# A change to a kernel

A Trainium2 kernel in raw Bass. Each change is traced through the code before it is run; then its result is given, and at the end why.

## The inputs

From the reference program:

~~~python
kernel_name = 'mk_early_fusion_d1_tok_img768_r4_5f6175'
~~~

The reference program's inputs, by name, type and shape:

~~~text
x: float32 [16, 224, 224, 3]
txt: float32 [16, 128, 192]
L0_tok_W: float32 [3840, 192]
L0_tok_b: float32 [192]
L0_attn_in_proj_w: float32 [16, 768, 192]
L0_attn_conv_w: float32 [16, 384, 1, 4]
L0_attn_conv_b: float32 [16, 384]
L0_attn_x_proj_w: float32 [16, 80, 384]
L0_attn_dt_proj_w: float32 [16, 384, 48]
L0_attn_dt_proj_b: float32 [16, 384]
L0_attn_A_log: float32 [16, 384, 16]
L0_attn_D: float32 [16, 384]
L0_attn_out_proj_w: float32 [16, 192, 384]
L0_attn_norm_w: float32 [16, 192]
L0_attn_final_norm_w: float32 [192]
L0_ffn_gate_weight: float32 [16, 192]
L0_ffn_Wg: float32 [16, 768, 192]
L0_ffn_Wu: float32 [16, 768, 192]
L0_ffn_Wd: float32 [16, 192, 768]
L0_ffn_Ws_g: float32 [384, 192]
L0_ffn_Ws_u: float32 [384, 192]
L0_ffn_Ws_d: float32 [192, 384]
~~~

## The kernel

This version passes the check below. Parts that the changes do not touch are left out, as marked.

~~~python
from contextlib import ExitStack
import numpy as np
import concourse.bass as bass
from concourse import mybir
ALU = mybir.AluOpType
ACT = mybir.ActivationFunctionType
F32 = mybir.dt.float32
BF16 = mybir.dt.bfloat16
F16 = mybir.dt.float16
I32 = mybir.dt.int32
U32 = mybir.dt.uint32
B = 16
# ... lines 13 to 17 left out
L = PATCHES + TXT
T = B * L
H = 192
HC = H // 2
I, N, R, KC, NL = 384, 16, 48, 4, 16
IT = I // 128
XROWS = 112
RB = R + 1
NQ = 4
# ... lines 27 to 33 stand in the diff
CAP = -(-T // E_N * 2)
FE, FS = 768, 384
EF, SF = FE // 128, FS // 128
CH = 8
CW = T // CH
TS = 108
TPL = L // TS
TPC = CW // TS
SL = CAP // TS
assert CAP == CW == TPC * TS and L == TPL * TS and CAP == SL * TS and CAP == 2 * L
BIAS = 32
def wait(eng, s, value):
    if not isinstance(value, int) or value > 0:
        eng.wait_ge(s, value)
# ... lines 48 to 53 left out
def reached(eng, s, count):
    if not isinstance(count, int) or count > 0:
        eng.wait_ge(s, count + BIAS)
def raise_counts(eng, *sems):
    for s in sems:
        eng.sem_inc(s, BIAS)
def embed(nc, cst, x_T, ins, raw_tables):
    patches, tok_w, tok_b, text, sel_raw, A_all = (
# ... lines 62 to 87 left out
    with ExitStack() as ctx:
        def sb(name, shape, dt=F32):
            return ctx.enter_context(nc.sbuf_tensor(name, shape, dt))
        def sem(name):
            return ctx.enter_context(nc.semaphore(name))
        w = sb("tok_w5", [HC, 5, 8, H])
# ... lines 94 to 100 stand in the diff
        s_x = [sem("s_x0"), sem("s_x1")]
        s_v = sem("s_v")
        s_mm = sem("s_mm")
        s_ev = sem("s_ev")
        s_cst = sem("s_cst")
        s_tab = sem("s_tab")
        with nc.Block() as block:
            @block.sync
            def _(sp):
                sp.dma_start(w[:, :, :, :].rearrange("p k c d -> p (k c d)"), tok_w).then_inc(s_w, 16)
                sp.dma_start(bias[:, :], tok_b).then_inc(s_w, 16)
                for i, (r, c, at, n, image) in enumerate(chunks):
                    wait(sp, s_mm, 2 * (i - 1))
# ... lines 114 to 140 left out
            def _(pe):
                pe.wait_ge(s_v, 20)
                for i, (r, c, at, n, image) in enumerate(chunks):
                    pe.wait_ge(s_x[i % 2], 16 * (i // 2 + 1))
                    for half in range(2):
                        wait(pe, s_ev, 2 * i + half - 3)
                        for kc in range(8):
# ... lines 148 to 150 left out
                            mm = pe.matmul(acc[:, 2 * (i % 2) + half, 0:n],
                                           wv[:, kc, edge_h + 2 * edge_w, half * HC:(half + 1) * HC],
                                           x_in[i % 2][:, kc, 0:n], start=(kc == 0), stop=(kc == 7))
                        mm.then_inc(s_mm, 1)
# ... lines 155 to 165 stand in the diff
                act.wait_ge(s_w, 32)
                for i, (r, c, at, n, image) in enumerate(chunks):
                    for half in range(2):
                        act.wait_ge(s_mm, 2 * i + half + 1)
                        out, shape = place(half, r, c, image)
                        src = acc[:, 2 * (i % 2) + half, 0:n]
                        if "r" in shape:
                            src = src.rearrange("p (b r c) -> p b r c", **shape)
                        elif "b" in shape:
                            src = src.rearrange("p (b c) -> p b c", **shape)
                        act.activation(out, src, ACT.Identity, bias=bias[:, half:half + 1]).then_inc(s_ev, 1)
def first_norm(nc, cst, x_T, h_rows):
    with ExitStack() as ctx:
        sq = ctx.enter_context(nc.sbuf_tensor("ln_sq", [HC, 2, L], F32))
        rs = ctx.enter_context(nc.sbuf_tensor("ln_rs", [HC, L], F32))
        ps = ctx.enter_context(nc.psum_tensor("ln_ps", [HC, 2, BANK], F32))
# ... lines 182 to 184 left out
        s_sq = ctx.enter_context(nc.semaphore("s_ln_squares"))
# ... lines 186 to 188 left out
        ones96 = cst["ones96"]
        with nc.Block() as block:
# ... lines 191 to 202 left out
            def _(pe):
                def step(b, centre=True, scale=True):
                    if centre:
                        after(pe, s_cen, 2 * b + 2)
                        for half in range(2):
                            mm = pe.matmul(ps[:, 0, 0:L], ones96[:, :], x_T[:, half, tokens(b + 1)],
                                           start=(half == 0), stop=(half == 1))
                        mm.then_inc(s_mean, 1)
                    if scale:
                        pe.wait_ge(s_sq, b + 1)
                        after(pe, s_rs, 2 * b)
                        for half in range(2):
                            mm = pe.matmul(ps[:, 1, 0:L], ones96[:, :], sq[:, half, :], start=(half == 0), stop=(half == 1))
# ... lines 216 to 219 left out
            def _(dve):
                def step(b, centre=True, scale=True):
# ... lines 222 to 227 left out
                    if scale:
                        after(dve, s_rs, 2 * b + 2)
                        for half in range(2):
                            dve.tensor_tensor(x_T[:, half, tokens(b)], x_T[:, half, tokens(b)], rs[:, :],
                                              ALU.mult).then_inc(s_out, 1)
# ... lines 233 to 236 left out
            def _(act):
                start_counts(act, s_rs)
                with act.Fori(0, B) as b:
# ... lines 240 to 242 left out
                    act.activation(sq[:, :, :], x_T[:, :, c], ACT.Square).then_inc(s_sq, 1)
                    after(act, s_var, b + 1)
                    after(act, s_out, 2 * b)
                    act.activation(rs[:, :], ps[:, 1, 0:L], ACT.Ln, bias=cst["eps"][0:HC, 0:1], scale=1.0 / H).then_inc(s_rs, 1)
                    after(act, s_rs, 2 * b + 1)
# ... lines 248 to 256 stand in the diff
        def sem(name):
            return ctx.enter_context(nc.semaphore(name))
        w_u = sb("w_u", [HC, 2, I])
# ... lines 260 to 265 left out
        A_cur = sb("A_cur", [128, IT * N])
        cb_cur = sb("cb_cur", [128, IT])
        nw_cur = sb("nw_cur", [HC, 2])
        A_all, cb_all, nw_all = params
# ... lines 270 to 272 left out
        u_raw = sb("u_raw", [128, IT, KC - 1 + L])
        u_pre = sb("u_pre", [128, IT, L])
        u_act = [sb(f"u_act{i}", [128, IT, L]) for i in range(2)]
# ... lines 276 to 294 stand in the diff
        y_ps = ps[:, 4:6, 0:YW]
        c_ps = ps[:, 6, 0:L]
        pj = ps[:, 7, 0:L]
        s_free = sem("s_free")
        s_exp = sem("s_exp")
        s_dbu = sem("s_dbu")
        s_scan = sem("s_scan")
        s_cbc = sem("s_cbc")
        s_prod = sem("s_prod")
        s_sum = sem("s_sum")
        s_skip = sem("s_skip")
        s_gate = sem("s_gate")
        s_out = sem("s_out")
        s_oev = sem("s_oev")
        s_sq = sem("s_sq")
        s_ss = sem("s_ss")
        s_lnss = sem("s_lnss")
        s_rstd = sem("s_rstd")
# ... lines 313 to 318 left out
        s_ua = sem("s_ua")
        s_xp = sem("s_xp")
        s_xpev = sem("s_xpev")
        s_dtp = sem("s_dtp")
        s_dtev = sem("s_dtev")
# ... lines 324 to 333 stand in the diff
        s_pA = sem("s_pA")
        s_pB = sem("s_pB")
# ... lines 336 to 341 stand in the diff
                                              sem("s_wd"))
        def cols(unit):
            if isinstance(unit, int):
                return slice(unit % B * L, unit % B * L + L)
            return bass.ds(unit % B * L, L)
        def layer(unit):
            return (unit if not isinstance(unit, int) else max(unit, 0)) // B
# ... lines 349 to 367 stand in the diff
            it, half, lo, hi = SKIPS[i]
            if i == 0:
                reached(pe, s_ua, u + 1)
                wait(pe, s_wd, 16 * (layer(u) + 1))
            at = half * YW + lo - it * L
            mm = pe.matmul(y_ps[:, half, lo:hi], w_d[:, it, :], u_act[par][:, it, at:at + hi - lo],
                           start=False, stop=False)
            if i == len(SKIPS) - 1:
                mm.then_inc(s_skip, 1)
        def te_z(pe, p, par, it):
            if it == 0:
                wait(pe, s_wz, 16 * (layer(p) + 1))
# ... lines 380 to 382 left out
            for c in range(2):
                mm = pe.matmul(pj, w_z[:, c, it * 128:it * 128 + 128], x_norm[par][:, c, :],
                               start=(c == 0), stop=(c == 1))
            mm.then_inc(s_z, 1)
        def te_out(pe, u, half, lone=False):
# ... lines 388 to 397 left out
            for it in range(IT):
                mm = pe.matmul(pj[0:HC, :], w_o[:, it, half * HC:(half + 1) * HC], y_gated[:, it, :],
                               start=False, stop=(it == IT - 1))
            mm.then_inc(s_out, 1)
        def te_u(pe, k, par, it, scan, b1):
# ... lines 403 to 413 left out
            for c in range(2):
                mm = pe.matmul(pj, w_u[:, c, it * 128:it * 128 + 128], x_norm[par][:, c, :],
                               start=(c == 0), stop=(c == 1))
            mm.then_inc(s_u, 1)
        def te_conv(pe, k, it):
# ... lines 419 to 423 left out
            for tap in range(KC):
                mm = pe.matmul(pj, w_cv[:, it * KC + tap, :], u_raw[:, it, tap:tap + L],
                               start=(tap == 0), stop=(tap == KC - 1))
            mm.then_inc(s_cv, 1)
        def te_ss(pe, j, b1):
# ... lines 429 to 433 left out
            for c in range(2):
                mm = pe.matmul(pj[0:HC, :], ones96[:, :], sq[:, c, :], start=(c == 0), stop=(c == 1))
            mm.then_inc(s_ss, 1)
        def te_xp(pe, k, par):
            reached(pe, s_cvev, 3 * k + 3)
            reached(pe, s_ua, k + 1)
            wait(pe, s_wx, 32 * (layer(k) + 1))
            for it in range(IT):
                mm = pe.matmul(pj[0:XROWS, :], w_x[:, it, :], u_act[par][:, it, :], start=(it == 0), stop=(it == IT - 1))
            mm.then_inc(s_xp, 1)
        def te_dt(pe, k, it):
            if it == 0:
                reached(pe, s_xpev, k + 1)
            else:
                reached(pe, s_dtev, 3 * k + it)
            pe.matmul(pj, w_dt[:, it * 128:it * 128 + 128], xp_rows[0:RB, :], start=True, stop=True).then_inc(s_dtp, 1)
# ... lines 450 to 468 stand in the diff
                    te_u(pe, k, par, n - 6, scan, b1)
                if n in (9, 10, 11) and a1:
                    te_conv(pe, k, n - 9)
                if n == 12 and a1:
# ... lines 473 to 486 stand in the diff
            act.copy(A_cur[:, :], pick(A_all, IT * N, u)).then_inc(s_pA, 1)
        def se_copy_cb(act, k):
            reached(act, s_cvev, 3 * k)
            act.copy(cb_cur[:, :], pick(cb_all, IT, k)).then_inc(s_pB, 1)
        def se_copy_nw(act, j):
            reached(act, s_xw, j)
            act.copy(nw_cur[:, :], pick(nw_all, 2, j)).then_inc(s_pN, 1)
        def se_z(act, p, it):
# ... lines 495 to 497 left out
            act.copy(z_pre[:, it, :], pj).then_inc(s_zev, 1)
        def se_out(act, u, half):
            reached(act, s_out, 2 * u + half + 1)
            act.sem_inc(s_held, 1)
# ... lines 502 to 522 left out
        def se_sq(act, j):
            reached(act, s_ss, j)
            act.sem_inc(s_held, 1)
            act.activation(sq[:, :, :], x_T[:, :, cols(j)], ACT.Square).then_inc(s_sq, 1)
        def se_log_ss(act, j):
            reached(act, s_ss, j + 1)
            reached(act, s_xn, j)
            act.activation(rstd[:, :], pj[0:HC, :], ACT.Ln, bias=cst["eps"][0:HC, 0:1], scale=1.0 / H).then_inc(s_lnss, 1)
        def se_rstd(act, j):
            reached(act, s_lnss, j + 1)
            act.activation(rstd[:, :], rstd[:, :], ACT.Exp, scale=-0.5).then_inc(s_rstd, 1)
        def se_weighted_x(act, j, par):
            reached(act, s_pN, j + 1)
            reached(act, s_z, 3 * (j - 1))
            act.sem_inc(s_held, 1)
            for c in range(2):
                ins = act.activation(x_norm[par][:, c, :], x_T[:, c, cols(j)], ACT.Copy, scale=nw_cur[:, c:c + 1])
# ... lines 540 to 573 stand in the diff
            if scan:
# ... lines 575 to 581 stand in the diff
                    se_softplus(act, p, 0)
                if n == 2:
                    act.preload_act_table_set(LOG_SET)
                    if b1:
                        se_softplus(act, p, 1)
                    se_log_ss(act, j)
                    act.preload_act_table_set(MAIN_SET)
                if n == 3:
                    se_rstd(act, j)
# ... lines 591 to 601 stand in the diff
                    se_weighted_x(act, j, other)
                if n in (6, 7) and scan:
                    se_out(act, u, n - 6)
                if n in (8, 9, 10) and a1:
# ... lines 606 to 608 left out
                if n in (11, 12, 13) and a1:
                    se_conv(act, k, n - 11)
                if n == 13 and a1:
                    se_silu(act, k, par, b1)
                if n == 14 and a1:
# ... lines 614 to 651 stand in the diff
            other = 1 - par
            for n in range(N):
# ... lines 654 to 675 stand in the diff
            pool.tensor_tensor(x_norm[par][:, :, :], x_norm[par][:, :, :],
                               rstd[:, :].unsqueeze(1).broadcast_to([HC, 2, L]), ALU.mult).then_inc(s_xn, 1)
# ... lines 678 to 703 stand in the diff
        def sp_store_b(sp, k, par):
            reached(sp, s_xpev, k + 1)
# ... lines 706 to 725 stand in the diff
            sp.dma_start(w_u[:, :, :].rearrange("p a b -> p (a b)"), at(weights["u"], HC, la)).then_inc(s_wu, 16)
        def load_wc(sp, la):
            sp.dma_start(w_cv[:, :, :].rearrange("p a b -> p (a b)"), at(weights["cv"], 128, la)).then_inc(s_wc, 16)
        def load_wd(sp, la):
            sp.dma_start(w_d[:, :, :].rearrange("p a b -> p (a b)"), at(weights["d"], 128, la)).then_inc(s_wd, 16)
        def load_wx(sp, la):
            sp.dma_start(w_x[:, :, :].rearrange("p a b -> p (a b)"), at(weights["x"], 128, la)).then_inc(s_wx, 16)
            sp.dma_start(w_dt[:, :], at(weights["dt"], RB, la)).then_inc(s_wx, 16)
        def load_wz(sp, la):
            sp.dma_start(w_z[:, :, :].rearrange("p a b -> p (a b)"), at(weights["z"], HC, la)).then_inc(s_wz, 16)
        def load_wo(sp, la):
            sp.dma_start(w_o[:, :, :].rearrange("p a b -> p (a b)"), at(weights["o"], 128, la)).then_inc(s_wo, 16)
# ... lines 738 to 746 left out
        with nc.Block() as block:
            @block.sync
            def _(sp):
# ... lines 750 to 756 left out
                with sp.Fori(0, NL) as la:
# ... lines 758 to 776 left out
                    def reload_z(q):
                        if q == 0:
                            reached(sp, s_z, 3 * (first + B))
                            sp.sem_inc(s_go, 1)
                            load_wz(sp, (la + 1) % NL)
                    def reload_d(q):
                        if q == 1:
                            reached(sp, s_skip, first + B)
                            sp.sem_inc(s_go, 1)
                            load_wd(sp, (la + 1) % NL)
                    sync_step(sp, first, 0, reload=reload_o)
# ... lines 788 to 790 left out
                            sync_step(sp, first + 2 * pair + par, par)
                    sync_step(sp, first + B - 4, 0)
                    sync_step(sp, first + B - 3, 1, reload=reload_u)
# ... lines 794 to 801 stand in the diff
                sp.wait_ge(s_wz, 16 * (NL + 1))
                sp.wait_ge(s_wd, 16 * (NL + 1))
                sp.wait_ge(s_wo, 16 * (NL + 1))
            @block.tensor
            def _(pe):
# ... lines 807 to 813 stand in the diff
                te_out(pe, UNITS, 0, lone=True)
                te_out(pe, UNITS, 1, lone=True)
# ... lines 816 to 822 stand in the diff
                all_units(scalar_step, act)
                se_dt(act, UNITS + 1, 1)
                se_dt(act, UNITS + 1, 2)
                se_out(act, UNITS, 0)
# ... lines 827 to 839 stand in the diff
                all_units(vector_step, dve)
                ve_product(dve, UNITS, -1)
                ve_gate(dve, UNITS, (UNITS - 1) % 2)
# ... lines 843 to 850 stand in the diff
                pool.memset(u_raw[:, :, 0:KC - 1], 0.0).then_inc(s_free, 1)
                pool.wait_ge(s_free, FREED)
                all_units(gpsimd_step, pool)
def shared_expert(nc, cst, x_T, h_rows, ins, n_rows, score_rows, out):
    ident, ones96 = cst["ident"], cst["ones96"]
    with ExitStack() as ctx:
        def sb(name, shape, dt=F32):
            return ctx.enter_context(nc.sbuf_tensor(name, shape, dt))
        def sem(name):
            return ctx.enter_context(nc.semaphore(name))
# ... lines 861 to 877 left out
        ps = ctx.enter_context(nc.psum_tensor("f_ps", [128, 8, BANK], F32))
# ... lines 879 to 883 left out
        s_sum = sem("f_sum")
        s_ln = sem("f_ln")
        s_sq = sem("f_sqd")
# ... lines 887 to 899 left out
        s_go = sem("f_go")
# ... lines 901 to 909 left out
        with nc.Block() as block:
# ... lines 911 to 943 left out
            def _(pe):
                def total(src, ready, count):
                    after(pe, ready, count)
                    for c in range(2):
                        mm = pe.matmul(p_sum, ones96[:, :], src[:, c, :], start=(c == 0), stop=(c == 1))
                    mm.then_inc(s_sum, 1)
                def gate_up(b, i, it):
                    after(pe, s_act, 6 * b + 2 * it)
                    j = (i + it) % 2
                    for w, p in ((w_g, p_g[j]), (w_u, p_u[j])):
                        for c in range(2):
                            mm = pe.matmul(p, w[:, c, it * 128:(it + 1) * 128], nrm[i][:, c, :],
# ... lines 956 to 1089 left out
def choose_tokens(nc, cst, ins, score_rows, index, weight):
    ident = cst["ident"]
    with ExitStack() as ctx:
        def sb(name, shape, dt=F32):
            return ctx.enter_context(nc.sbuf_tensor(name, shape, dt))
        def sem(name):
            return ctx.enter_context(nc.semaphore(name))
        same = sb("c_same", [128, 128])
        before = sb("c_before", [128, 128])
# ... lines 1099 to 1122 left out
        ps = ctx.enter_context(nc.psum_tensor("c_ps", [128, 8, BANK], F32))
# ... lines 1124 to 1130 left out
        s_sp = sem("c_split")
# ... lines 1132 to 1261 left out
def experts(nc, cst, ins, n_rows, index, weight, out):
    ident = cst["ident"]
    with ExitStack() as ctx:
        def sb(name, shape, dt=F32):
            return ctx.enter_context(nc.sbuf_tensor(name, shape, dt))
        def sem(name):
            return ctx.enter_context(nc.semaphore(name))
# ... lines 1269 to 1273 left out
        rows = [sb(f"e_rows{i}", [TS, SL, H]) for i in range(2)]
# ... lines 1275 to 1279 left out
        ps = ctx.enter_context(nc.psum_tensor("e_ps", [128, 8, BANK], F32))
# ... lines 1281 to 1293 left out
        s_go = sem("e_go")
# ... lines 1295 to 1299 left out
        with nc.Block() as block:
# ... lines 1301 to 1347 left out
            def _(pe):
                def turn(e, i, pair):
                    pe.wait_ge(s_row[i], 16 * SL * (pair + 1))
                    for t in range(SL):
                        after(pe, s_x, SL * e + t)
                        for c in range(2):
                            mm = pe.transpose(ps[0:HC, t % 2, c * TS:(c + 1) * TS], rows[i][:, t, c * HC:(c + 1) * HC],
                                              ident[0:TS, 0:TS])
                        mm.then_inc(s_tr, 1)
                def body(e, i, pair):
# ... lines 1358 to 1360 left out
                    for r in range(GU):
                        f, half = r // 2, r % 2
                        after(pe, s_act, GU * e + r)
                        for w, bank in ((w_g, 2), (w_u, 4)):
                            for c in range(2):
                                mm = pe.matmul(ps[:, bank + half, 0:L], w[i][:, c, f * 128:(f + 1) * 128],
# ... lines 1367 to 1369 left out
                    for t in range(SL):
                        after(pe, s_y, SL * e + t - 1 + SL)
                        for f in range(EF):
                            mm = pe.matmul(ps[0:TS, 6 + t % 2, 0:H], av[:, f, t * TS:(t + 1) * TS], w_d[i][:, f, :],
# ... lines 1374 to 1400 left out
            def _(dve):
                def body(e, i, pair):
                    for r in range(GU):
# ... lines 1404 to 1411 left out
                        dve.tensor_tensor(av[:, f, half * L:(half + 1) * L], gg[r % 2][:, :], ps[:, 4 + half, 0:L],
                                          ALU.mult).then_inc(s_act, 1)
                    dve.wait_ge(s_ix, 2 * e + 2)
                    after(dve, s_old, e)
                    for t in range(SL):
                        after(dve, s_dn, SL * e + t + 1 + SL)
                        dve.tensor_scalar(y[i][:, t, :], ps[0:TS, 6 + t % 2, 0:H], wt[i][:, t:t + 1], 0.5,
                                          ALU.mult, ALU.mult).then_inc(s_y, 1)
                start_counts(dve, s_act, s_gg, s_y)
                dve.sem_inc(s_act, 1)
                dve.sem_inc(s_gg, 1)
                dve.sem_inc(s_y, SL)
                pairs(dve, body)
# ... lines 1425 to 1430 stand in the diff
        def sb(name, shape, dt=F32):
# ... lines 1432 to 1438 stand in the diff
            x_T = stream.enter_context(nc.sbuf_tensor("x_T", [HC, 2, T], F32))
            with ExitStack() as scoped:
                tables = {name: scoped.enter_context(nc.sbuf_tensor("tab" + name, [rows, NL * width], F32))
                          for name, rows, width in (("A", 128, IT * N), ("cb", 128, IT), ("nw", HC, 2))}
# ... lines 1443 to 1449 stand in the diff
        choose_tokens(nc, cst, ins, score_rows, index, weight)
        experts(nc, cst, ins, n_rows, index, weight, out)
def halves(w):
    *lead, _, n = w.shape
    return np.moveaxis(w.reshape(*lead, 2, HC, n), -3, -2).reshape(*lead, HC, 2 * n)
def lay_out(a):
    x = a["x"].reshape(B, G, 2, HP, G, 2, HP, C_IN).transpose(2, 5, 3, 6, 7, 0, 1, 4)
# ... lines 1457 to 1461 left out
    patches = np.concatenate([p.reshape(HC, 8, -1) for p in parts], axis=2)
    tok_w = a["L0_tok_W"].reshape(2, HP, 2, HP, 5, C_IN, H).transpose(4, 0, 2, 1, 3, 5, 6)
    tok_w = tok_w.reshape(5, 8, HC, H).transpose(2, 0, 1, 3).reshape(HC, 5 * 8 * H)
    text = a["txt"].transpose(2, 0, 1).reshape(2, HC, B, TXT)
# ... lines 1466 to 1472 stand in the diff
        rows = np.arange(128)
        tiles[:, rows, :, :, rows] = w.reshape(NL, IT, 128, k).transpose(2, 0, 1, 3)
        return tiles
    in_T = a["L0_attn_in_proj_w"].transpose(0, 2, 1)
    xp = a["L0_attn_x_proj_w"]
    xp_pad = np.zeros((NL, XROWS, I), xp.dtype)
    xp_pad[:, 0:R], xp_pad[:, 64:64 + N], xp_pad[:, 96:96 + N] = xp[:, 0:R], xp[:, R + N:], xp[:, R:R + N]
    def k_tiles(w):
# ... lines 1481 to 1489 stand in the diff
    number = np.stack([token // 64, token % 64], axis=3).astype(f32).reshape(TS, TPC * 128 * 2)
    comb = np.array([[64, 0], [1, 0], [0, 1], [0, 1], [0, 1]], f32)
    return {
        "patches": patches, "tok_w": tok_w, "tok_b": a["L0_tok_b"].reshape(2, HC).T, "text": text,
        "tab_A": tab_A, "tab_cb": channels(a["L0_attn_conv_b"][:, :, None]),
        "tab_nw": a["L0_attn_norm_w"].reshape(NL, 2, HC).transpose(2, 0, 1).reshape(HC, NL * 2),
# ... lines 1496 to 1499 left out
        "w_dt": np.concatenate([a["L0_attn_dt_proj_w"].transpose(0, 2, 1), a["L0_attn_dt_proj_b"][:, None, :]],
                               axis=1).reshape(NL * RB, I),
        "w_o": k_tiles(a["L0_attn_out_proj_w"].transpose(0, 2, 1)).reshape(NL * 128, IT * H),
        "fw": a["L0_attn_final_norm_w"].reshape(2, HC).T,
        "w_gate": halves(a["L0_ffn_gate_weight"].T),
        "ws_g": halves(a["L0_ffn_Ws_g"].T), "ws_u": halves(a["L0_ffn_Ws_u"].T), "ws_d": k_tiles(a["L0_ffn_Ws_d"].T),
# ... lines 1506 to 1512 stand in the diff
    }
def kernel(**inputs):
    import concourse.bacc as bacc
    from concourse.bass_utils import run_bass_kernel_spmd
    nc = bacc.Bacc("TRN2", target_bir_lowering=False, num_devices=1)
    arrays = {k: np.ascontiguousarray(v) for k, v in lay_out({k: np.asarray(v) for k, v in inputs.items()}).items()}
    ins = {k: nc.dram_tensor("in_" + k, v.shape, mybir.dt.from_np(v.dtype), kind="ExternalInput").ap()
# ... lines 1520 to 1524 left out
~~~

## The check

Each version is built for the chip and then run in the instruction-level simulator with its race detector on. The run must end, and the outputs must be finite and agree with the reference within bounds. A version can fail by a data race, a semaphore race, a deadlock, NaN or inf, wrong values, a read of memory that it has not written, or a refusal by the build. The simulator fills memory that was never written with NaN and refuses most reads of bytes that still belong to an earlier tile.

## Change 1, to the kernel above

~~~diff
--- before.py
+++ after.py
@@ -27,7 +27,9 @@
 UNITS = B * NL
 BANK = 512
 YW = IT * L // 2
-RING = 4
+NR = 4
+RING = 8
+DRING = 4
 EPS = 1e-5
 HALF_ULP = 2.0 ** -24
 E_N = 16
@@ -94,7 +96,6 @@
         wv = sb("tok_wv", [HC, 8, 4, H])
         bias = sb("tok_bias", [HC, 2])
         x_in = [sb(f"patch_in{i}", [HC, 8, NX]) for i in range(2)]
-        sel_f = sb("sel_f", [80, N * 128])
         acc = ctx.enter_context(nc.psum_tensor("tok_acc", [HC, 4, BANK], F32))
         s_w = sem("s_tokw")
         s_txt = sem("s_txt")
@@ -155,11 +156,11 @@
             @block.scalar
             def _(act):
                 act.dma_start(cst["ident"][:, :], ins["ident"]).then_inc(s_cst, 16)
-                act.dma_start(sel_f[:, :], sel_raw).then_inc(s_cst, 16)
+                act.dma_start(cst["sel_c"][64:80, :, :].rearrange("p q m -> p (q m)"), sel_raw).then_inc(s_cst, 16)
+                act.dma_start(cst["fold"][:, :], ins["fold"]).then_inc(s_cst, 16)
                 for name in ("A", "cb", "nw"):
                     act.dma_start(raw_tables[name][:, :], ins["tab_" + name]).then_inc(s_cst, 16)
-                act.wait_ge(s_cst, 80)
-                act.copy(cst["sel_c"][:, :, :].rearrange("p n m -> p (n m)"), sel_f[:, :])
+                act.wait_ge(s_cst, 96)
                 act.activation(A_all[:, :], A_all[:, :], ACT.Exp).then_inc(s_tab, 1)
                 act.wait_ge(s_tab, 1)
                 act.mul(A_all[:, :], A_all[:, :], -1.0)
@@ -248,9 +249,9 @@
                     act.activation(rs[:, :], rs[:, :], ACT.Exp, scale=-0.5).then_inc(s_rs, 1)
 MAIN_SET = "exp_and_others"
 LOG_SET = "natural_log"
-FREED = 2 + RING + 2 + 1 + 1 + RING + 2 + 1 + 1
-def run_layers(nc, cst, x_T, params, weights, b_rows):
-    ident, ones96, sel_c = cst["ident"], cst["ones96"], cst["sel_c"]
+FREED = 2 + RING + 1 + 1 + 2 + 1 + 1
+def run_layers(nc, cst, x_T, params, weights, b_rows, dt_rows, dtu_rows):
+    ident, ones96, sel_c, fold = cst["ident"], cst["ones96"], cst["sel_c"], cst["fold"]
     with ExitStack() as ctx:
         def sb(name, shape, dt=F32):
             return ctx.enter_context(nc.sbuf_tensor(name, shape, dt))
@@ -276,19 +277,17 @@
         z_pre = sb("z_pre", [128, IT, L])
         z_act = [sb(f"z_act{i}", [128, IT, L]) for i in range(2)]
         xp_rows = sb("xp_rows", [XROWS, L])
-        dt_pos = sb("dt_pos", [128, IT, L])
         exp_x = sb("exp_x", [128, IT, L])
-        log_w = sb("log_w", [128, IT, L])
         one_e = sb("one_e", [128, IT, L])
-        c_rest = sb("c_rest", [48, L])
-        c_split = [sb(f"c_split{i}", [80, L], BF16) for i in range(2)]
-        dt = [sb(f"dt{i}", [128, IT, L]) for i in range(2)]
-        dtu = [sb(f"dtu{i}", [128, IT, L]) for i in range(2)]
+        c_rows = [sb(f"c_rows{i}", [80, L]) for i in range(2)]
+        dt = sb("dt", [128, IT, L])
+        dtu = sb("dtu", [128, IT, L])
+        dt_rep = sb("dt_rep", [128, NR, IT, L])
+        dtu_rep = sb("dtu_rep", [128, NR, IT, L])
         y_gated = sb("y_gated", [128, IT, L])
-        b_bc = sb("b_bc", [128, N, L])
-        dbu = [sb(f"dbu{i}", [128, IT, L]) for i in range(RING)]
+        b_rep = sb("b_rep", [128, NQ, L])
+        dbu = [sb(f"dbu{i}", [128, IT, L]) for i in range(DRING)]
         h = [sb(f"h{i}", [128, IT, L]) for i in range(RING)]
-        hc = [sb(f"hc{i}", [128, IT, L]) for i in range(RING)]
         ps = ctx.enter_context(nc.psum_tensor("ps", [128, 8, BANK], F32))
         ps_flat = ps[:, :, :].rearrange("p b c -> p (b c)")
         decay = [ps_flat[:, 0:IT * L], ps_flat[:, 2 * BANK:2 * BANK + IT * L]]
@@ -324,10 +323,7 @@
         s_sp = sem("s_sp")
         s_d1 = sem("s_d1")
         s_dt = sem("s_dt")
-        s_chi = sem("s_chi")
-        s_cr = sem("s_cr")
-        s_cmid = sem("s_cmid")
-        s_clo = sem("s_clo")
+        s_cq = sem("s_cq")
         s_z = sem("s_z")
         s_zev = sem("s_zev")
         s_za = sem("s_za")
@@ -336,6 +332,9 @@
         s_pN = sem("s_pN")
         s_bst = sem("s_bst")
         s_bq = [sem(f"s_bq{q}") for q in range(NQ)]
+        s_dst = [sem("s_dst_dt"), sem("s_dst_dtu")]
+        s_dtr = [sem(f"s_dtr{r}") for r in range(NR)]
+        s_dur = [sem(f"s_dur{r}") for r in range(NR)]
         s_held = sem("s_held")
         s_go = sem("s_go")
         s_wu, s_wx, s_wz, s_wo, s_wc, s_wd = (sem("s_wu"), sem("s_wx"), sem("s_wz"), sem("s_wo"), sem("s_wc"),
@@ -349,19 +348,20 @@
         def pick(table, width, unit):
             la = layer(unit) % NL
             return table[:, la * width:(la + 1) * width] if isinstance(la, int) else table[:, bass.ds(la * width, width)]
-        def te_bcast(pe, u, par, n):
-            if n == 0:
-                reached(pe, s_clo, u + 1)
-            reached(pe, s_prod, 16 * u + n + 1)
-            pe.matmul(c_ps, sel_c[:, n, :], c_split[par][:, :], start=True, stop=True).then_inc(s_cbc, 1)
-        def te_sum(pe, u, n):
-            reached(pe, s_prod, 16 * u + n + 2)
-            if n == 0:
+        def te_bcast(pe, u, par, q):
+            if q == 0:
+                reached(pe, s_cq, u + 1)
+            reached(pe, s_prod, 16 * u + 4 * q + 1)
+            pe.matmul(c_ps, sel_c[64:80, q, :], c_rows[par][64:80, :], start=True, stop=True).then_inc(s_cbc, 1)
+        def te_sum(pe, u, q):
+            reached(pe, s_prod, 16 * u + 4 * q + 5)
+            if q == 0:
                 reached(pe, s_gate, u + 1)
-            src = hc[n % RING][:, :, :].rearrange("p i t -> p (i t)")
             for half in range(2):
-                mm = pe.matmul(y_ps[:, half, :], ident[:, :], src[:, half * YW:(half + 1) * YW],
-                               start=(n == 0), stop=(n % N == N - 1))
+                for r in range(NR):
+                    src = h[(4 * q + r) % RING][:, :, :].rearrange("p i t -> p (i t)")
+                    mm = pe.matmul(y_ps[32 * r:32 * r + 32, half, :], fold[:, :], src[:, half * YW:(half + 1) * YW],
+                                   start=(q == 0), stop=(q % NQ == NQ - 1))
             mm.then_inc(s_sum, 1)
         SKIPS = ((0, 0, 0, L), (1, 0, L, YW), (1, 1, 0, 2 * L - YW), (2, 1, 2 * L - YW, YW))
         def te_skip(pe, u, par, i):
@@ -450,19 +450,19 @@
         def tensor_step(pe, u, par, scan=True, a1=True, b1=True):
             p, k, j = u + 1, u + 2, u + 3
             for n in range(N):
-                if scan:
-                    te_bcast(pe, u, par, n)
-                    if n != 1:
-                        te_sum(pe, u, n - 1)
+                if scan and n % 4 == 1:
+                    te_bcast(pe, u, par, n // 4)
+                if scan and n == 1:
+                    te_sum(pe, u, -1)
+                if scan and n in (6, 10, 14):
+                    te_sum(pe, u, n // 4 - 1)
                 if n == 0:
                     te_ss(pe, j, b1)
                 if n in (1, 2, 3) and b1:
                     te_z(pe, p, 1 - par, n - 1)
-                if n == 1 and scan:
-                    te_sum(pe, u, 0)
-                if n in (2, 3) and scan:
-                    te_skip(pe, u, par, 2 * n - 4)
-                    te_skip(pe, u, par, 2 * n - 3)
+                if n in (8, 9) and scan:
+                    te_skip(pe, u, par, 2 * n - 16)
+                    te_skip(pe, u, par, 2 * n - 15)
                 if n in (4, 5) and scan:
                     te_out(pe, u, n - 4)
                 if n in (6, 7, 8) and a1:
@@ -473,14 +473,15 @@
                     te_xp(pe, k, par)
                 if n in (13, 14, 15) and a1:
                     te_dt(pe, k, n - 13)
-        def se_decay(act, u, par, n):
-            if n == 0:
-                reached(act, s_dt, 3 * u + 2)
+        def se_decay(act, u, s):
+            if s == 0:
                 reached(act, s_pA, u + 1)
-            reached(act, s_scan, 16 * u + n - 1)
+            if s < NR:
+                wait(act, s_dtr[s], 16 * (u + 1))
+            reached(act, s_scan, 16 * u + s - 1)
             for it in range(IT):
-                ins = act.activation(decay[n % 2][:, it * L + 1:(it + 1) * L], dt[par][:, it, 1:L], ACT.Exp,
-                                     scale=A_cur[:, it * N + n:it * N + n + 1])
+                ins = act.activation(decay[s % 2][:, it * L + 1:(it + 1) * L], dt_rep[:, s % NR, it, 1:L], ACT.Exp,
+                                     scale=A_cur[:, it * N + s:it * N + s + 1])
             ins.then_inc(s_exp, 1)
         def se_copy_A(act, u):
             reached(act, s_exp, 16 * u)
@@ -540,34 +541,31 @@
             ins.then_inc(s_xw, 1)
         def se_xp(act, k):
             reached(act, s_xp, k + 1)
-            reached(act, s_cr, k)
             wait(act, s_bst, 16 * k)
             act.activation(xp_rows[:, :], pj[0:XROWS, :], ACT.Identity, bias=ident[0:XROWS, R:R + 1]).then_inc(s_xpev, 1)
         def se_dt(act, k, it):
             reached(act, s_dtp, 3 * k + it + 1)
             if it == 0:
                 reached(act, s_sp, 3 * k)
-                reached(act, s_dt, 3 * k - 2)
+                wait(act, s_dst[0], 16 * k)
+                wait(act, s_dst[1], 16 * k)
             act.activation(exp_x[:, it, :], pj, ACT.Abs)
-            act.activation(dt_pos[:, it, :], pj, ACT.Relu).then_inc(s_dtev, 1)
+            act.activation(dt[:, it, :], pj, ACT.Relu).then_inc(s_dtev, 1)
         def se_softplus(act, p, step):
             if step == 0:
                 reached(act, s_dtev, 3 * p + 3)
                 act.activation(exp_x[:, :, :], exp_x[:, :, :], ACT.Exp, scale=-1.0).then_inc(s_sp, 1)
             elif step == 1:
                 reached(act, s_sp, 3 * p + 1)
-                reached(act, s_dt, 3 * p - 1)
-                act.activation(log_w[:, :, :], exp_x[:, :, :], ACT.Ln, bias=cst["one"][:, 0:1]).then_inc(s_sp, 1)
+                wait(act, s_dst[1], 16 * p)
+                act.activation(dtu[:, :, :], exp_x[:, :, :], ACT.Ln, bias=cst["one"][:, 0:1]).then_inc(s_sp, 1)
             else:
                 reached(act, s_d1, p)
                 act.activation(one_e[:, :, :], exp_x[:, :, :], ACT.Identity, bias=cst["one"][:, 0:1]).then_inc(s_sp, 1)
-        def se_chi(act, p, par):
+        def se_c_rows(act, p, par):
             reached(act, s_xpev, p + 1)
-            reached(act, s_cbc, 16 * p - 16)
-            act.copy(c_split[par][64:80, :], xp_rows[64:80, :]).then_inc(s_chi, 1)
-        def se_cmid(act, p, par):
-            reached(act, s_cr, p + 1)
-            act.copy(c_split[par][32:48, :], c_rest[32:48, :]).then_inc(s_cmid, 1)
+            reached(act, s_cbc, 4 * p - 4)
+            act.copy(c_rows[par][64:80, :], xp_rows[64:80, :]).then_inc(s_cq, 1)
         def scalar_step(act, u, par, scan=True, a1=True, b1=True):
             p, k, j = u + 1, u + 2, u + 3
             other = 1 - par
@@ -575,7 +573,7 @@
                 se_copy_A(act, u)
             for n in range(N):
                 if scan:
-                    se_decay(act, u, par, n)
+                    se_decay(act, u, n)
                 if n in (0, 1) and b1:
                     se_dt(act, p, n + 1)
                 if n == 1 and b1:
@@ -591,11 +589,9 @@
                     se_copy_nw(act, j)
                 if n == 3 and b1:
                     se_softplus(act, p, 2)
-                    se_chi(act, p, other)
+                    se_c_rows(act, p, other)
                 if n in (3, 4, 5) and b1:
                     se_z(act, p, n - 3)
-                if n == 5 and b1:
-                    se_cmid(act, p, other)
                 if n == 5 and a1:
                     se_copy_cb(act, k)
                 if n == 6:
@@ -614,38 +610,30 @@
                     se_xp(act, k)
                 if n == 15 and a1:
                     se_dt(act, k, 0)
-        def ve_scan(dve, u, n):
-            reached(dve, s_exp, 16 * u + n + 1)
-            reached(dve, s_dbu, 16 * u + n + 1)
-            reached(dve, s_prod, 16 * u + n - 2)
-            dve.tensor_tensor_scan(h[n % RING][:, :, :].rearrange("p i t -> p (i t)"), decay[n % 2],
-                                   dbu[n % RING][:, :, :].rearrange("p i t -> p (i t)"),
+        def ve_scan(dve, u, s):
+            reached(dve, s_exp, 16 * u + s + 1)
+            reached(dve, s_dbu, 16 * u + s + 1)
+            if s % 4 == 0:
+                reached(dve, s_sum, 4 * u + s // 4)
+            dve.tensor_tensor_scan(h[s % RING][:, :, :].rearrange("p i t -> p (i t)"), decay[s % 2],
+                                   dbu[s % DRING][:, :, :].rearrange("p i t -> p (i t)"),
                                    0.0, ALU.mult, ALU.add).then_inc(s_scan, 1)
-        def ve_product(dve, u, n):
-            reached(dve, s_cbc, 16 * u + n + 1)
-            reached(dve, s_scan, 16 * u + n + 1)
-            reached(dve, s_sum, 16 * u + n - 2)
-            dve.tensor_tensor(hc[n % RING][:, :, :], h[n % RING][:, :, :],
+        def ve_product(dve, u, s):
+            if s % 4 == 0:
+                reached(dve, s_cbc, 4 * u + s // 4 + 1)
+            reached(dve, s_scan, 16 * u + s + 1)
+            dve.tensor_tensor(h[s % RING][:, :, :], h[s % RING][:, :, :],
                               c_ps.unsqueeze(1).broadcast_to([128, IT, L]), ALU.mult).then_inc(s_prod, 1)
         def ve_gate(dve, u, par):
-            reached(dve, s_sum, 16 * u + 1)
+            reached(dve, s_sum, 4 * u + 1)
             reached(dve, s_za, u)
             reached(dve, s_out, 2 * u)
             dve.tensor_tensor(y_gated[:, :, :].rearrange("p i t -> p (i t)").rearrange("p (a b) -> p a b", a=2),
                               y_ps, z_act[par][:, :, :].rearrange("p i t -> p (i t)").rearrange("p (a b) -> p a b", a=2),
                               ALU.mult).then_inc(s_gate, 1)
-        def ve_c_rest(dve, p, par):
-            reached(dve, s_chi, p + 1)
-            reached(dve, s_clo, p)
-            dve.tensor_tensor(c_rest[32:48, :], xp_rows[64:80, :], c_split[par][64:80, :],
-                              ALU.subtract).then_inc(s_cr, 1)
-        def ve_c_low(dve, p, par):
-            reached(dve, s_cmid, p + 1)
-            dve.tensor_tensor(c_split[par][0:16, :], c_rest[32:48, :], c_split[par][32:48, :],
-                              ALU.subtract).then_inc(s_clo, 1)
         def ve_log_error(dve, p):
             reached(dve, s_sp, 3 * p + 3)
-            dve.scalar_tensor_tensor(out=log_w[:, :, :], in0=one_e[:, :, :], scalar=-1.0, in1=log_w[:, :, :],
+            dve.scalar_tensor_tensor(out=dtu[:, :, :], in0=one_e[:, :, :], scalar=-1.0, in1=dtu[:, :, :],
                                      op0=ALU.add, op1=ALU.subtract).then_inc(s_d1, 1)
         def vector_step(dve, u, par, scan=True, a1=True, b1=True):
             p = u + 1
@@ -654,22 +642,19 @@
                 if scan:
                     ve_scan(dve, u, n)
                     ve_product(dve, u, n - 1)
-                if n == 1 and scan:
+                if n == 2 and scan:
                     ve_gate(dve, u, other)
-                if n == 3 and b1:
-                    ve_c_rest(dve, p, other)
                 if n == 4 and b1:
                     ve_log_error(dve, p)
-                if n == 6 and b1:
-                    ve_c_low(dve, p, other)
-        def ge_dbu(pool, u, par, n):
-            if n == 0:
-                reached(pool, s_dt, 3 * (u + 1))
-            if n % (N // NQ) == 0:
-                wait(pool, s_bq[n // (N // NQ)], 16 * (u + 1))
-            reached(pool, s_scan, 16 * u + n - 3)
-            pool.tensor_tensor(dbu[n % RING][:, :, :], dtu[par][:, :, :],
-                               b_bc[:, n, :].unsqueeze(1).broadcast_to([128, IT, L]), ALU.mult).then_inc(s_dbu, 1)
+        def ge_dbu(pool, u, s):
+            q, r = s // NR, s % NR
+            if s < NR:
+                wait(pool, s_dur[r], 16 * (u + 1))
+            if r == 0:
+                wait(pool, s_bq[q], 16 * (u + 1))
+            reached(pool, s_scan, 16 * u + s + 1 - DRING)
+            pool.tensor_tensor(dbu[s % DRING][:, :, :], dtu_rep[:, r, :, :],
+                               b_rep[:, q, :].unsqueeze(1).broadcast_to([128, IT, L]), ALU.mult).then_inc(s_dbu, 1)
         def ge_x_norm(pool, j, par):
             reached(pool, s_rstd, j + 1)
             reached(pool, s_xw, j + 1)
@@ -678,26 +663,24 @@
         def ge_dt(pool, p, par, step):
             if step == 0:
                 reached(pool, s_sp, 3 * p + 1)
-                reached(pool, s_exp, 16 * p - 16)
-                pool.tensor_tensor(dt[par][:, :, :], dt_pos[:, :, :], exp_x[:, :, :], ALU.add).then_inc(s_dt, 1)
+                pool.tensor_tensor(dt[:, :, :], dt[:, :, :], exp_x[:, :, :], ALU.add).then_inc(s_dt, 1)
             elif step == 1:
                 reached(pool, s_dt, 3 * p + 1)
                 reached(pool, s_d1, p + 1)
-                pool.tensor_tensor(dt[par][:, :, :], dt[par][:, :, :], log_w[:, :, :], ALU.subtract).then_inc(s_dt, 1)
+                pool.tensor_tensor(dt[:, :, :], dt[:, :, :], dtu[:, :, :], ALU.subtract).then_inc(s_dt, 1)
             else:
                 reached(pool, s_dt, 3 * p + 2)
                 reached(pool, s_ua, p + 1)
-                pool.tensor_tensor(dtu[par][:, :, :], dt[par][:, :, :], u_act[par][:, :, :], ALU.mult).then_inc(s_dt, 1)
+                pool.tensor_tensor(dtu[:, :, :], dt[:, :, :], u_act[par][:, :, :], ALU.mult).then_inc(s_dt, 1)
         def gpsimd_step(pool, u, par, scan=True, a1=True, b1=True):
             p = u + 1
             for n in range(N):
                 if scan:
-                    ge_dbu(pool, u, par, n)
-                if n == 2 and b1:
+                    ge_dbu(pool, u, n)
+                if n == 5 and b1:
                     ge_dt(pool, p, 1 - par, 0)
-                if n == 6 and b1:
+                if n == 7 and b1:
                     ge_dt(pool, p, 1 - par, 1)
-                if n == 8 and b1:
                     ge_dt(pool, p, 1 - par, 2)
                 if n == 10:
                     ge_x_norm(pool, u + 3, 1 - par)
@@ -706,20 +689,57 @@
             for q in range(NQ):
                 wait(sp, s_bq[q], 16 * (k - 1))
             sp.dma_start(b_rows[par], xp_rows[96:112, :]).then_inc(s_bst, 16)
+        def sp_load_b(sp, u, par, q):
+            reached(sp, s_dbu, 16 * u + 4 * (q + 1))
+            sp.sem_inc(s_go, 1)
+            wait(sp, s_bst, 16 * (u + 2))
+            sp.dma_start(b_rep[:, q, :], b_rows[1 - par, 4 * q:4 * q + 4, :].unsqueeze(1).broadcast_to([4, 32, L])
+                         ).then_inc(s_bq[q], 16)
+        def sp_store_dt(sp, p, which):
+            reached(sp, s_dt, 3 * p + 2 + which)
+            sp.sem_inc(s_go, 1)
+            for s in (s_dur if which else s_dtr):
+                wait(sp, s, 16 * p)
+            src, rows = ((dt, dt_rows), (dtu, dtu_rows))[which]
+            sp.dma_start(rows, src[:, :, :].rearrange("p i t -> p (i t)")).then_inc(s_dst[which], 16)
+        def sp_load_dt(sp, u, r):
+            reached(sp, s_exp, 16 * u + 12 + r + 1)
+            sp.sem_inc(s_go, 1)
+            wait(sp, s_dst[0], 16 * (u + 2))
+            sp.dma_start(dt_rep[:, r, :, :].rearrange("p i t -> p (i t)"),
+                         dt_rows[32 * r:32 * r + 32, :].unsqueeze(0).broadcast_to([4, 32, IT * L])).then_inc(s_dtr[r], 16)
+        def sp_load_dtu(sp, u, r):
+            reached(sp, s_dbu, 16 * u + 12 + r + 1)
+            sp.sem_inc(s_go, 1)
+            wait(sp, s_dst[1], 16 * (u + 2))
+            sp.dma_start(dtu_rep[:, r, :, :].rearrange("p i t -> p (i t)"),
+                         dtu_rows[32 * r:32 * r + 32, :].unsqueeze(0).broadcast_to([4, 32, IT * L])).then_inc(s_dur[r], 16)
         def sync_step(sp, u, par, scan=True, a1=True, b1=True, reload=None):
+            p = u + 1
             for q in range(NQ):
-                if b1:
-                    reached(sp, s_dbu, 16 * u + (q + 1) * (N // NQ))
-                    sp.sem_inc(s_go, 1)
-                    wait(sp, s_bst, 16 * (u + 2))
-                    nq = N // NQ
-                    sp.dma_start(b_bc[:, q * nq:(q + 1) * nq, :].rearrange("p n t -> p (n t)"),
-                                 b_rows[1 - par, q * nq:(q + 1) * nq, :].rearrange("n t -> (n t)").partition_broadcast(128)
-                                 ).then_inc(s_bq[q], 16)
-                if reload:
+                if b1 and q < 3:
+                    sp_load_b(sp, u, par, q)
+                if b1 and q == 1:
+                    sp_store_dt(sp, p, 0)
+                    sp_store_dt(sp, p, 1)
+                if reload and q < 2:
                     reload(q)
-                if q == 2 and a1:
-                    sp_store_b(sp, u + 2, par)
+            if b1:
+                for r in range(NR):
+                    sp_load_dtu(sp, u, r)
+                sp_load_b(sp, u, par, 3)
+                for r in range(2):
+                    sp_load_dt(sp, u, r)
+            if reload:
+                reload(2)
+            if b1:
+                sp_load_dt(sp, u, 2)
+            if a1:
+                sp_store_b(sp, u + 2, par)
+            if b1:
+                sp_load_dt(sp, u, 3)
+            if reload:
+                reload(3)
         def at(weight, rows, la):
             return weight[la * rows:(la + 1) * rows] if isinstance(la, int) else weight[bass.ds(la * rows, rows)]
         def load_wu(sp, la):
@@ -794,8 +814,8 @@
                     sync_step(sp, first + B - 2, 0, reload=reload_z)
                     sync_step(sp, first + B - 1, 1, reload=reload_d)
                 sp.wait_ge(s_bst, 16 * (UNITS + 2))
-                for q in range(NQ):
-                    sp.wait_ge(s_bq[q], 16 * (UNITS + 1))
+                for s in s_bq + s_dtr + s_dur + s_dst:
+                    sp.wait_ge(s, 16 * (UNITS + 1))
                 sp.wait_ge(s_wu, 16 * (NL + 1))
                 sp.wait_ge(s_wc, 16 * (NL + 1))
                 sp.wait_ge(s_wx, 32 * (NL + 1))
@@ -807,7 +827,7 @@
                 raise_counts(pe, s_skip, s_cbc, s_sum, s_u, s_cv, s_out, s_ss, s_xp, s_dtp, s_z)
                 pe.wait_ge(s_free, FREED)
                 for half in range(2):
-                    pe.matmul(y_ps[:, half, :], ident[:, :], hc[0][:, :, :].rearrange("p i t -> p (i t)")[:, 0:YW],
+                    pe.matmul(y_ps[:, half, :], ident[:, :], h[0][:, :, :].rearrange("p i t -> p (i t)")[:, 0:YW],
                               start=True, stop=False)
                 all_units(tensor_step, pe)
                 te_sum(pe, UNITS, -1)
@@ -816,7 +836,7 @@
             @block.scalar
             def _(act):
                 raise_counts(act, s_xw, s_exp, s_pA, s_pB, s_pN, s_ur, s_cvev, s_ua, s_za, s_xpev, s_dtev, s_sp,
-                             s_chi, s_cmid, s_oev, s_sq, s_lnss, s_rstd, s_zev)
+                             s_cq, s_oev, s_sq, s_lnss, s_rstd, s_zev)
                 act.preload_act_table_set(MAIN_SET)
                 act.wait_ge(s_free, FREED)
                 se_sq(act, 0)
@@ -827,13 +847,11 @@
                 se_out(act, UNITS, 1)
             @block.vector
             def _(dve):
-                raise_counts(dve, s_scan, s_prod, s_gate, s_d1, s_cr, s_clo)
+                raise_counts(dve, s_scan, s_prod, s_gate, s_d1)
                 for d in decay:
                     dve.memset(d, 0.0).then_inc(s_free, 1)
                 for i in range(RING):
                     dve.memset(h[i][:, :, :], 0.0).then_inc(s_free, 1)
-                for i in range(2):
-                    dve.memset(c_split[i][:, :], 0.0).then_inc(s_free, 1)
                 dve.memset(c_ps, 0.0).then_inc(s_free, 1)
                 dve.memset(y_ps, 0.0).then_inc(s_free, 1)
                 dve.wait_ge(s_free, FREED)
@@ -843,8 +861,6 @@
             @block.gpsimd
             def _(pool):
                 raise_counts(pool, s_dbu, s_dt, s_xn)
-                for i in range(RING):
-                    pool.memset(hc[i][:, :, :], 0.0).then_inc(s_free, 1)
                 for i in range(2):
                     pool.memset(z_act[i][:, :, :], 0.0).then_inc(s_free, 1)
                 pool.memset(y_gated[:, :, :], 0.0).then_inc(s_free, 1)
@@ -1425,6 +1441,8 @@
 def program(nc, ins, out):
     h_rows = nc.dram_tensor("h_rows", (HC, 2 * T), F32, kind="Internal").ap()
     b_rows = nc.dram_tensor("b_rows", (2, N, L), F32, kind="Internal").ap()
+    dt_rows = nc.dram_tensor("dt_rows", (128, IT * L), F32, kind="Internal").ap()
+    dtu_rows = nc.dram_tensor("dtu_rows", (128, IT * L), F32, kind="Internal").ap()
     n_rows = nc.dram_tensor("n_rows", (T, H), F32, kind="Internal").ap()
     score_rows = nc.dram_tensor("score_rows", (E_N, T), F32, kind="Internal").ap()
     with ExitStack() as ctx:
@@ -1432,7 +1450,7 @@
             return ctx.enter_context(nc.sbuf_tensor(name, shape, dt))
         cst = {
             "ident": sb("ident", [128, 128]), "ones96": sb("ones96", [HC, HC]),
-            "sel_c": sb("sel_c", [80, N, 128], BF16), "eps": sb("eps", [128, 1]),
+            "sel_c": sb("sel_c", [80, NQ, 128]), "fold": sb("fold", [128, 32]), "eps": sb("eps", [128, 1]),
             "one": sb("one", [128, 1]),
         }
         with ExitStack() as stream:
@@ -1443,7 +1461,8 @@
                 embed(nc, cst, x_T, ins, tables)
                 first_norm(nc, cst, x_T, h_rows)
                 weights = {k: ins["w_" + k] for k in ("u", "z", "cv", "x", "dt", "d", "o")}
-                run_layers(nc, cst, x_T, [tables[k] for k in ("A", "cb", "nw")], weights, b_rows)
+                run_layers(nc, cst, x_T, [tables[k] for k in ("A", "cb", "nw")], weights, b_rows, dt_rows,
+                           dtu_rows)
             shared_expert(nc, cst, x_T, h_rows, ins, n_rows, score_rows, out)
         index = sb("index", [TS, E_N * SL], U32)
         weight = sb("weight", [TS, E_N * SL])
@@ -1466,7 +1485,7 @@
     def channels(w):
         return w.reshape(NL, IT, 128, -1).transpose(2, 0, 3, 1).reshape(128, -1)
     conv = a["L0_attn_conv_w"].reshape(NL, I, KC)
-    tab_A = a["L0_attn_A_log"].reshape(NL, IT, 128, N).transpose(2, 0, 1, 3).reshape(128, -1)
+    tab_A = a["L0_attn_A_log"].reshape(NL, IT, NR, 32, NQ, 4).transpose(5, 3, 0, 1, 4, 2).reshape(128, -1)
     def on_diagonal(w):
         k = w.shape[2]
         tiles = np.zeros((NL, 128, IT, k, 128), w.dtype)
@@ -1481,9 +1500,9 @@
         *lead, k, n = w.shape
         return np.moveaxis(w.reshape(*lead, k // 128, 128, n), -3, -2).reshape(*lead, 128, k // 128 * n)
     f32 = np.float32
-    sel = np.zeros((80, N, 128), f32)
+    sel = np.zeros((N, NQ, 4, 32), f32)
     for n in range(N):
-        sel[[n, 32 + n, 64 + n], n, :] = 1
+        sel[n, n // 4, n % 4, :] = 1
     e_of, c_of = np.arange(128) // CH, np.arange(128) % CH
     same = (e_of[:, None] == e_of[None, :])
     token = (c_of[None, None, :] * CW + np.arange(TPC)[None, :, None] * TS + np.arange(TS)[:, None, None])
@@ -1506,7 +1525,7 @@
         "we_g": halves(a["L0_ffn_Wg"].transpose(0, 2, 1)).reshape(E_N * HC, 2 * FE),
         "we_u": halves(a["L0_ffn_Wu"].transpose(0, 2, 1)).reshape(E_N * HC, 2 * FE),
         "we_d": k_tiles(a["L0_ffn_Wd"].transpose(0, 2, 1)).reshape(E_N * 128, EF * H),
-        "ident": np.eye(128, dtype=f32), "sel_c": sel.reshape(80, N * 128),
+        "ident": np.eye(128, dtype=f32), "sel_c": sel.reshape(N, NQ * 128), "fold": np.tile(np.eye(32, dtype=f32), (4, 1)),
         "same": same.astype(f32), "before": (same & (c_of[:, None] < c_of[None, :])).astype(f32),
         "iota": np.broadcast_to(np.arange(1, CAP + 1), (TS, CAP)).astype(np.float16),
         "number": number, "comb": comb,
~~~

### Trace

1. Hunks in order.
   - Constants: `RING` 4→8, with new `NR = 4` and `DRING = 4`.
   - `embed`: `sel_f` goes; `sel_c` rows 64 to 79 and `fold` come by DMA; `s_cst` 80→96.
   - `FREED` is re-summed; `run_layers` gains two DRAM buffers.
   - SBUF: `dt_pos`, `log_w`, `c_rest`, `c_split`, `hc`, `b_bc` go; `c_rows`, `dt_rep`, `dtu_rep`, `b_rep` come; `dt` and `dtu` become single.
   - Semaphores: four C-split ones become `s_cq`; `s_dst`, `s_dtr`, `s_dur` are added.
   - PE: broadcast and sum per group of four; skips move to n = 8, 9.
   - ACT, DVE, Pool and SP: new indices, waits and DMA order. Host: `tab_A`, `sel`, `fold`.

2. Constants and start. `s_cst` receives ident, sel, fold and three tables: 6·16 = 96. `FREED` = 2+8+1+1+2+1+1 = 16. DVE clears 2 decay, 8 h, c_ps and y_ps (12); Pool clears 2 z_act, y_gated and u_raw (4). The sum is 16.

3. Space, in units of 4L bytes. Out: dt_pos 3, log_w 3, c_rest 1, c_split 1, one dt 3, one dtu 3, b_bc 16, hc 12 = 42. In: c_rows 2, dt_rep 12, dtu_rep 12, b_rep 4, four more h 12 = 42. `sel_c` falls from 4096 to 2048 bytes and `fold` costs 128, so the total shrinks.

4. Does the layout agree on every operand? Partition 32m+c at step s = 4q+r should hold state 4q+m and channel 128·it+32r+c. `tab_A` goes (NL, IT, r, c, q, m) → (m, c, NL, IT, q, r), so column it·16+4q+r is `it * N + s`. `dt_rows[32r:32r+32]` repeated four times gives channel 32r+c. `b_rows[.., 4q:4q+4]` repeated 32 times gives state 4q+m. `sel[n, n//4, n%4, :]` sends C row n to partitions 32(n%4) onward, and C sits at `xp_pad[:, 64:64 + N]`. `fold` adds over m into `y_ps[32r:32r+32]`. All agree.

5. Operand rules for PE. The broadcast has lhsT and rhs both at 64:80, row tile 64, both fp32. The fold matmul has K = 128, M = 32 and output at 0/32/64/96, which the Trainium skill (TensorE page) lists as column tiles. N = YW stays within a bank. The PSUM page says `first_mm` clears the bank only on the quadrants written. At q = 0 each r opens its own quadrant in both banks, so no r wipes another. Skips (`start=False`) come at n = 8, 9 after `te_sum(u, 0)` at n = 6, with all bits set. At u = 0 the opening ident matmul starts all quadrants before `te_sum(0, -1)`.

6. Counts for h. Product s leaves `s_prod` = 16u+s+2, since s = -1 comes first. `te_sum` q waits 16u+4q+5, which is product 4q+3. `te_bcast` q waits 16u+4q+1, product 4q-1, so c_ps is free. `te_sum` q leaves `s_sum` = 4u+q+2. Scan 4q waits 4u+q, the sum of group q-2, the former owner of those ring slots. Example u = 0, s = 8: it needs 2, i.e. `te_sum(0, 0)`. Product s = -1 has s % 4 = 3, so no `s_cbc` wait; it reads cleared c_ps and h[7]. The last sum is 4·UNITS+1, which the final gate asks for.

7. y_ps bank. The gate waits `s_sum` 4u+1 (sum -1) at DVE n = 2; `te_sum(u, 0)` waits `s_gate` u+1. Nothing on PE writes banks 4 and 5 between.

8. dbu, decay and c_rows. `ge_dbu` waits 16u+s-3, scan s-4, four slots. Decay waits 16u+s-1, scan s-2, two slots. `se_c_rows` waits `s_cbc` 4p-4, the broadcasts through unit p-2, matching two buffers. With `s_cr` gone, what holds `se_xp` from overwriting rows 64:80? The only remaining C reader is `se_c_rows` at n = 3 on ACT itself; `te_xp` waits `s_ua` k+1, an ACT increment later than that copy, and `se_xp` waits `s_xp` k+1.

9. Single dt and dtu. `se_dt(k, 0)` waits both `s_dst` at 16k: stores for unit k-1 are complete. The dtu store waited `s_dt` 3p+3, so Pool's last read of dt is covered too. `se_softplus` step 1 writes dtu after `s_dst[1]` 16p, the store of p-1. Then `ve_log_error` updates dtu in place after 3p+3; Pool step 1 reads after `s_d1`; step 2 overwrites after its own 3p+2. The borrowed buffer is ordered throughout.

10. DRAM round trip. The store for p waits all four `s_dtr` (or `s_dur`) at 16p, the loads of p-1. `sp_load_dt(u, r)` waits `s_exp` 16u+13+r, the last reader of slot r, and `s_dst[0]` 16(u+2). At u = -1 the first waits vanish and 16 is asked, store 0. One DMA per semaphore is outstanding, so partial increments cannot mix. b loads wait `s_bst` 16(u+2), and `b_rows` has two halves. The end waits 16·(UNITS+1) match p = 0..UNITS.

11. Can SP's order stall the rest? In step u the stores need Pool n = 7, which needs `s_d1` from DVE n = 4 and ACT n = 3. ACT n = 15 `se_dt(k, 0)` needs those stores, issued at SP q = 1. `store_b` needs ACT n = 14; load_dt 3 needs exp 16u+16, issued before `se_dt` at n = 15. PE n = 15 `te_dt(k, 2)` needs ACT's next n = 0, whose decay needs `s_dtr[0]`, loaded before `reload(2)`. `reload_d` at q = 1 waits PE n = 9, which needs product 7, fed by b and dtu loads of the previous step. The bodies of `reload_o` and `reload_u` are left out.

12. PE against DVE. Product 4 (DVE n = 5) needs broadcast 1 (PE n = 5), behind `te_out` 0, whose pj needs ACT n = 5, decay 5, scan 3: done. Product 8 needs broadcast 2 at PE n = 9, behind `te_u` 2, which at most needs ACT n = 9, scan 7: done. Product 12 needs broadcast 3 at n = 13, behind `te_xp`, needing ACT n = 13, scan 11: done. Scan 12 needs `te_sum(u, 1)` at n = 10, product 7. No cycle closes.

13. DMA shapes. Destinations are [128, L] or [128, IT·L] and sources [4, 32, ...] with equal element counts; the SBUF side steps partitions only in dim 0, and the repeat is on the source, which the DMA page allows. Whether the builder wants equal shapes is not shown.

14. Weighing. No count disagrees. The riskiest new access is the reuse of single `dt`/`dtu`, closed by `wait(act, s_dst[1], 16 * k)`. What remains is a refusal over the broadcast DMA shapes or an unseen wait in left-out lines. A pass is forecast.

Verdict before the run: it passes the check (chance of passing: 70 in 100).

### Result

The version passed the check.

## Why change 1 passed

A near version failed with a data race:

~~~text
RaceCondition: Single-core race (core 0)
WRITE(dt) without proper synchronization with prior op READ(dt) which is Pool instruction #14, but this WRITE is only synchronized with Pool instructions through #13.
Prior Instruction I-3212 :  PL TensorTensor wait:S[s_ua]>=33 out=[dt.float32@dtu_set:[[972, 128], [1, 972]]] in=[dt.float32@dt_set:[[972, 128], [1, 972]], dt.float32@u_act0_set:[[972, 128], [1, 972]]] op=AluOpType.mult  update:S[s_dt]++1
Current Instruction I-2261 : ACT Activation out=[dt.float32@dt_set:[[972, 128], [1, 324]]] in=[dt.float32@ps_set+3584:[[4096, 128], [1, 324]], 0, 1, 0] func=ActivationFunctionType.Relu  update:S[s_dtev]++1
~~~

From that version to this one:

~~~diff
--- before.py
+++ after.py
@@ -549,4 +549,5 @@
                 reached(act, s_sp, 3 * k)
                 wait(act, s_dst[0], 16 * k)
+                wait(act, s_dst[1], 16 * k)
             act.activation(exp_x[:, it, :], pj, ACT.Abs)
             act.activation(dt[:, it, :], pj, ACT.Relu).then_inc(s_dtev, 1)
@@ -614,5 +615,5 @@
             reached(dve, s_dbu, 16 * u + s + 1)
             if s % 4 == 0:
-                reached(dve, s_sum, 4 * u + s // 4 - 1)
+                reached(dve, s_sum, 4 * u + s // 4)
             dve.tensor_tensor_scan(h[s % RING][:, :, :].rearrange("p i t -> p (i t)"), decay[s % 2],
                                    dbu[s % DRING][:, :, :].rearrange("p i t -> p (i t)"),
@@ -697,4 +698,5 @@
         def sp_store_dt(sp, p, which):
             reached(sp, s_dt, 3 * p + 2 + which)
+            sp.sem_inc(s_go, 1)
             for s in (s_dur if which else s_dtr):
                 wait(sp, s, 16 * p)
~~~

The place most likely to break is the now single `dt`: `se_dt` writes it with Relu for unit k while Pool may still be reading it for unit k-1. Two lines guard it, `wait(act, s_dst[0], 16 * k)` and `wait(act, s_dst[1], 16 * k)`. The `dt` store waits for `s_dt` 3p+2, so its completion covers Pool steps 0 and 1 only. The last reader is step 2, the `dtu = dt * u_act` multiply, counted at 3p+3; the `dtu` store waits for exactly that.

The near version lacked the second wait. It differed in two more places that do not order `dt`: its scan waited for `4 * u + s // 4 - 1`, one `te_sum` too early for the `h` slots that it rewrites, a fault that this message does not report, and `sp_store_dt` lacked an `s_go` increment. Its message names that pair: I-3212, the Pool multiply reading `dt`, and I-2261, the Relu writing it, "only synchronized with Pool instructions through #13" while the read is #14. `S[s_ua]>=33` is count 1 plus the 32 bias, so p = 0, and the writer is likely k = 1.

The deciding rule comes from the code's counts, and the message confirms it: a rewrite must wait on something that follows every reader on another engine. The old kernel had two `dt` buffers and a separate `dt_pos`, and of Pool's work `se_dt` waited only for the earlier add that read `dt_pos`, `reached(act, s_dt, 3 * k - 2)`.

On a chip. No chip run of this version is shown, and a pass in the simulator leaves that open.

The trace in hindsight. Step 9 decided it: "The dtu store waited `s_dt` 3p+3, so Pool's last read of dt is covered too" is the relation whose break the message reports. The relation of step 6, "Scan 4q waits 4u+q, the sum of group q-2", was also broken in the near version, which waited one count less. The end counts in step 10 depend on `early`, which is left out; step 11 says the bodies of `reload_o` and `reload_u` are missing; step 12 rests on left-out waits of `te_out`, `te_u` and `te_conv`. The result settles for the builder and simulator the doubt in step 13 about the broadcast DMA shapes, and shows that no left-out wait deadlocks there.

To carry over. When a double buffer becomes a single one, list every reader of the old contents and check that the rewrite's wait follows the last of them; of other engines' reads, a store's completion covers only those that its issuing engine had waited for when it issued the store.
